# A change to a kernel

A Trainium2 kernel in raw Bass. Each change is traced through the code before it is run; then its result is given, and at the end why.

## The inputs

From the reference program:

~~~python
kernel_name = 'mk_adj_ffn_d2_adj_r2_13e86f'
~~~

The reference program's inputs, by name, type and shape:

~~~text
x: float32 [128, 128, 128]
adj: int32 [128, 128]
L0_gnn_W: float32 [128, 128]
L0_gnn_a: float32 [256, 1]
L0_ffn_gamma: float32 [128]
L0_ffn_beta: float32 [128]
L0_ffn_Wr: float32 [128, 8]
L0_ffn_br: float32 [8]
L0_ffn_W1: float32 [8, 128, 256]
L0_ffn_b1: float32 [8, 256]
L0_ffn_W2: float32 [8, 256, 128]
L0_ffn_b2: float32 [8, 128]
L1_gnn_W: float32 [128, 128]
L1_gnn_a: float32 [256, 1]
L1_ffn_router_w: float32 [32, 128]
L1_ffn_router_b: float32 [32]
L1_ffn_W1: float32 [32, 128, 32]
L1_ffn_b1: float32 [32, 32]
L1_ffn_W2: float32 [32, 32, 128]
L1_ffn_b2: float32 [32, 128]
~~~

## The kernel

This version passes the check below. Parts that the changes do not touch are left out, as marked.

~~~python
from contextlib import ExitStack
import concourse.bass as bass
from concourse import mybir
F32 = mybir.dt.float32
F32R = mybir.dt.float32r
BF16 = mybir.dt.bfloat16
I32 = mybir.dt.int32
U32 = mybir.dt.uint32
ALU = mybir.AluOpType
ACT = mybir.ActivationFunctionType
AX = mybir.AxisListType
P = 128
NGRAPH = 128
G = 4
T = G * P
NGROUP = NGRAPH // G
E0, H0 = 8, 256
C0 = H0 // P
E1, H1 = 32, 32
NCH = E1 * H1 // P
SLOTS = 8
assert E0 == SLOTS and NCH == SLOTS
# ... lines 23 to 31 stand in the diff
        self.n = 2 * j + (p - lag)
        self.fixed = isinstance(j, int)
    @property
    def par(self):
        return (self.p - self.lag) % 2
    @property
    def half(self):
        return self.j + (self.p - self.lag) // 2
    def live(self):
        return not self.fixed or 0 <= self.n < NGROUP
    def before(self, k):
        return At(self.j, self.p, self.lag + k)
    def count(self, per, k):
        if not self.fixed:
            return per * self.n + k
        if self.n < 0:
            return None
        return per * NGROUP if self.n >= NGROUP else per * self.n + k
def program(nc, x, adj, W_0, a_0, gamma, beta, Wr, br, W1_0, b1_0, W2_0, b2_0,
            W_1, a_1, rw, rb, W1_1, b1_1, W2_1, b2_1, out):
    ctx = ExitStack()
    with ctx:
        def sb(name, shape, dt=F32):
            return ctx.enter_context(nc.sbuf_tensor(name, shape, dt))
# ... lines 56 to 58 left out
        def sem(name):
            if name not in sems:
                sems[name] = ctx.enter_context(nc.semaphore(name))
            return sems[name]
        def after(eng, name, g, per=1, k=1):
            v = g.count(per, k)
            if v is not None:
                eng.wait_ge(sem(name), v)
# ... lines 67 to 71 left out
        Wg = [sb(f"Wg{l}", [P, P + 1]) for l in range(2)]
# ... lines 73 to 79 left out
        wr_sb = sb("wr_sb", [P, E0])
        brow = sb("brow", [P, E0])
        rw_row = sb("rw_row", [E1, P])
        rwT = sb("rwT", [P, E1])
        rbrow = sb("rbrow", [P, E1])
        iota_i = sb("iota_i", [P, E1], I32)
        iota = sb("iota", [P, E1])
# ... lines 87 to 94 left out
        v1hi = sb("v1hi", [P, E1 * H1], F32R)
        v1lo = sb("v1lo", [P, E1 * H1], F32R)
        v2hi = sb("v2hi", [P, NCH, P], F32R)
        v2lo = sb("v2lo", [P, NCH, P], F32R)
# ... lines 99 to 126 stand in the diff
        top = {k: sb(f"top{k}", [P, G, 8]) for k in "CF"}
        idx = {k: sb(f"idx{k}", [P, G, 8], U32) for k in "CF"}
        idf = {k: sb(f"idf{k}", [P, G, 2]) for k in "CF"}
        dif = sb("dif", [P, G])
        th = sb("th", [P, G])
# ... lines 132 to 136 left out
        wT = [sb(f"wT{p}", [64, T], F32R) for p in range(2)]
        wb = [sb(f"wb{s}", [P, T]) for s in range(2)]
        x1n = sb("x1n", [P, G, P])
        ohc = sb("ohc", [P, G, 3 * E1])
        ohT = [sb(f"ohT{p}", [3 * E1, T], F32R) for p in range(2)]
        with ExitStack() as early:
            def raw(name, shape, dt=F32):
# ... lines 144 to 151 left out
            selraw = raw("selraw", [96, E1 * H1])
            selhi = raw("selhi", [96, E1 * H1], F32R)
            arow = raw("arow", [P, 2, 2, P])
            wprod = raw("wprod", [P, 2, 2, P])
# ... lines 156 to 161 stand in the diff
        rhi = [sb(f"rhi{s}", [P, T], F32R) for s in range(2)]
        rlo = [sb(f"rlo{s}", [P, T], F32R) for s in range(2)]
        ym = [sb(f"ym{s}", [P, T]) for s in range(2)]
# ... lines 165 to 168 left out
        OB = pb("O")
        TP0 = pb("TP0")
        TP1 = pb("TP1")
        HB = pb("H")
        SB = pb("S")
        TPB = dict(A=TP0, B=TP0, C=TP0, E=TP1, F=TP1)
        def g4(t):
            return t[:, :].rearrange("p (g f) -> p g f", g=G)
        def each(body):
            def run(eng, *a):
                for i in range(FIRST):
                    body(i // 2, i % 2)
                with eng.Fori(FIRST // 2, NGROUP // 2) as j:
                    for p in range(2):
                        body(j, p)
# ... lines 184 to 191 stand in the diff
            else:
                after(eng, "d_l2", g.before(1), E0, E0 + s - 1)
# ... lines 194 to 199 left out
        xg = x.rearrange("(n g) t f -> n t g f", g=G)
# ... lines 201 to 203 left out
        def _(sp):
            def const(dst, src):
                sp.dma_start(dst, src).then_inc(sem("const_in"), 16)
# ... lines 207 to 223 left out
                const(c2raw[32 * r:32 * r + 32, :], b2_1)
            const(b2row[:, :], b2_0)
# ... lines 226 to 237 stand in the diff
                    sp.dma_start(og[g.n], fin[g.par][:, :, :]).then_inc(sem(f"stored{g.par}"), 16)
            body(sp)
            for p in range(2):
                sp.wait_ge(sem(f"stored{p}"), 16 * (NGROUP // 2))
        @block.gpsimd
        def _(pool):
# ... lines 244 to 254 left out
            pool.iota(iota_i[:, :], pattern=[[1, E1]], base=0, channel_multiplier=0).then_inc(sem("iota"), 1)
            pool.wait_ge(sem("b1_in"), 32)
            pool.wait_ge(sem("masked"), 1)
            pool.wait_ge(sem("iota"), 1)
# ... lines 259 to 264 left out
            def rstd(k, g):
# ... lines 266 to 269 left out
                if k != "C":
                    after(pool, f"xn{k}", g.before(1))
                    pool.tensor_tensor(rs[k][:, :], ve[k][:, :], neghalf[:, :], ALU.pow).then_inc(sem(f"rstd{k}"), 1)
# ... lines 273 to 281 left out
                pool.tensor_scalar(c[1], c[2], EPS, None, ALU.add).then_inc(sem("second"), 1)
# ... lines 283 to 285 left out
                after(pool, f"xn{k}", g.before(1))
                pool.tensor_tensor(rs[k][:, :], c[0], c[3], ALU.mult).then_inc(sem(f"rstd{k}"), 1)
            @each
# ... lines 289 to 306 stand in the diff
                        if e >= 2:
                            after(pool, "ysum", g, SLOTS - 1, e - 1)
                        to = acc[g.par]
                        pool.tensor_tensor(to[:, :], to[:, :], ym[e % 2][:, :], ALU.add).then_inc(sem("ysum"), 1)
            body(pool)
        @block.scalar
        def _(act):
            def xT_out(k, g):
                after(act, f"xn_ps{k}", g)
                if k in "AE":
                    after(act, f"s_ps{k}", g.before(1))
                    act.activation(xnT[k][:, :], TPB[k][:, :], ACT.Copy).then_inc(sem(f"xnT{k}"), 1)
                    return
                after(act, f"lg_ps{k}", g.before(1))
                after(act, f"xlo{k}", g.before(1))
                user, n = ("d_l1", E0 * C0) if k == "C" else ("m_l1", NCH)
                if k == "C":
                    act.activation(xnT[k][:, :], TPB[k][:, :], ACT.Identity, scale=gcol[:, 0:1], bias=bcol[:, 0:1])
                    after(act, user, g.before(2), n, n)
                    act.activation(xhi[k][g.par][:, :], TPB[k][:, :], ACT.Identity, scale=gcol[:, 0:1],
                                   bias=bcol[:, 0:1]).then_inc(sem(f"xnT{k}"), 1)
                else:
                    act.activation(xnT[k][:, :], TPB[k][:, :], ACT.Copy)
                    after(act, user, g.before(2), n, n)
# ... lines 331 to 344 stand in the diff
                    if g.live():
                        after(act, f"score{src}", g)
                        after(act, f"pr_ps{k}", g.before(1))
                        after(act, f"rsum{k}", g.before(1))
                        act.activation(pr[k][:, :, :], sc[src][:, :, :], ACT.Exp).then_inc(sem(f"pr{k}"), 1)
# ... lines 350 to 357 stand in the diff
                for s in range(SLOTS):
                    g = at["D"]
                    if g.live():
                        for c in range(C0):
# ... lines 362 to 367 left out
                            act.activation(hid[s % 2][c][:, :], ZB[c][:, :], ACT.Gelu,
                                           bias=b1col[:, n:n + 1]).then_inc(sem("gelu"), 1)
# ... lines 370 to 375 stand in the diff
                        else:
                            after(act, "ym", g.before(1), E0, E0 + s - 1)
                        act.activation(wb[s % 2][:, :], ZB[0][:, :], ACT.Copy).then_inc(sem("wb"), 1)
# ... lines 379 to 384 left out
                    if s == 0 and g.live():
                        after(act, "m_l2", g, NCH, NCH)
                        after(act, "out_ps", g.before(1))
# ... lines 388 to 420 stand in the diff
                            after(act, "m_l2", g.before(2), NCH, NCH)
                            act.activation(ohT[g.par][:, :], TP0[0:3 * E1, :], ACT.Copy).then_inc(sem("ohT"), 1)
            body(act)
        @block.vector
        def _(dve):
# ... lines 426 to 459 left out
            dve.wait_ge(sem("iota"), 1)
# ... lines 461 to 471 left out
            dve.tensor_copy(b1col[:, :], TP0[:, E1:E1 + E0 * C0]).then_inc(sem("cols"), 1)
            dve.wait_ge(sem("cols"), 1)
            def stats(k, g, xin):
                for n in range(G):
                    last = dve.bn_stats(st[k][:, n, :], xin[:, n, :])
                last.then_inc(sem(f"stats{k}"), 1)
# ... lines 478 to 480 left out
                for n in range(G):
                    last = dve.bn_aggr(mv[k][:, n, :], st[k][:, n, :])
                last.then_inc(sem(f"moments{k}"), 1)
            def norm(k, g, xin):
                after(dve, f"rstd{k}", g)
                after(dve, f"xn_ps{k}", g.before(1))
                for n in range(G):
# ... lines 488 to 501 stand in the diff
                                         ALU.max).then_inc(sem(f"leaky{k}"), 1)
                after(dve, f"leaky{k}", g)
                dve.reduce_max(em[k][:, :], sc[k][:, :, :], AX.X).then_inc(sem(f"rowmax{k}"), 1)
                after(dve, f"rowmax{k}", g)
                dve.tensor_tensor(sc[k][:, :, :], sc[k][:, :, :], em[k][:, :].unsqueeze(2).broadcast_to([P, G, P]),
                                  ALU.subtract).then_inc(sem(f"score{k}"), 1)
            def row_sums(k, g):
                after(dve, f"pr{k}", g)
                dve.reduce_sum(rsum[k][:, :], pr[k][:, :, :], AX.X).then_inc(sem(f"rsum{k}"), 1)
                after(dve, f"rsum{k}", g)
                after(dve, f"z{k}", g.before(1))
                dve.reciprocal(rinv[k][:, :], rsum[k][:, :]).then_inc(sem(f"rinv{k}"), 1)
            def attended(k, g):
                after(dve, f"rinv{k}", g)
                after(dve, f"att_ps{k}", g)
                if k == "B":
                    after(dve, "x1a", g.before(1))
                dve.tensor_tensor(z[k][:, :, :], g4(HB), rinv[k][:, :].unsqueeze(2).broadcast_to([P, G, P]),
                                  ALU.mult).then_inc(sem(f"z{k}"), 1)
                after(dve, f"z{k}", g)
            def logits(k, g, bias, n):
                after(dve, f"lg_ps{k}", g)
                dve.tensor_tensor(lg[k][:, :, :], SB[:, 0:G * n].rearrange("p (g e) -> p g e", g=G),
                                  bias[:, :].unsqueeze(1).broadcast_to([P, G, n]), ALU.add).then_inc(sem(f"lg{k}"), 1)
                started(dve)
                after(dve, f"lg{k}", g)
                for q in range(G):
                    last = dve.max(top[k][:, q, :], lg[k][:, q, :])
                last.then_inc(sem(f"top{k}"), 1)
                started(dve)
                after(dve, f"top{k}", g)
                for q in range(G):
                    last = dve.max_index(idx[k][:, q, :], top[k][:, q, :], lg[k][:, q, :])
                last.then_inc(sem(f"idx{k}"), 1)
                after(dve, f"idx{k}", g)
                dve.tensor_copy(idf[k][:, :, :], idx[k][:, :, 0:2]).then_inc(sem(f"idf{k}"), 1)
            @each
            def body(j, p):
# ... lines 540 to 564 stand in the diff
                    if g.live():
                        after(dve, "d_l2", g, E0, e + 1)
                        after(dve, "wb", g, E0, e + 1)
                        if e == 0:
                            after(dve, "y_ps", g.before(2))
                            to = acc[g.par]
                        else:
                            to = ym[e % 2]
                            if e >= 3:
                                after(dve, "ysum", g, SLOTS - 1, e - 2)
                            else:
                                after(dve, "ysum", g.before(1), SLOTS - 1, SLOTS - 1 + min(e - 2, 0))
                        dve.scalar_tensor_tensor(to[:, :], YB[:, :], b2col[:, e:e + 1], wb[e % 2][:, :], ALU.add,
                                                 ALU.mult).then_inc(sem("ym"), 1)
                    if M.live():
                        after(dve, "relu", M, NCH, s + 1)
                        m2_done(dve, M, s)
                        dve.scalar_tensor_tensor(rlo[s % 2][:, :], ZB[1][:, :], 0.0,
# ... lines 583 to 608 stand in the diff
                            dve.scalar_tensor_tensor(x3[F.par][:, :, :], z["F"][:, :, :], 0.0, x2[F.par][:, :, :], ALU.max,
                                                     ALU.add).then_inc(sem("x3"), 1)
                            after(dve, "x3", F)
                            stats("F", F, x3[F.par])
                        if E.live():
# ... lines 614 to 639 stand in the diff
                            dve.tensor_tensor(dif[:, :], top["C"][:, :, 0], top["C"][:, :, 1], ALU.subtract).then_inc(sem("dif"), 1)
                            after(dve, "idfC", C)
                            for n in range(2):
# ... lines 643 to 663 stand in the diff
                            dve.tensor_scalar(w01[:, 1, :], th[:, :], -0.5, 0.5, ALU.mult, ALU.add).then_inc(sem("w01"), 1)
# ... lines 665 to 670 left out
                            dve.tensor_tensor(wgt[:, :, :], ohw[:, 0, :, :], ohw[:, 1, :, :], ALU.add).then_inc(sem("wgt"), 1)
                            after(dve, "wgt", C)
                            after(dve, "wT_ps", C.before(1))
                            dve.tensor_copy(wcat[:, :, 0:E0].bitcast(F32R), wgt[:, :, :]).then_inc(sem("whi"), 1)
# ... lines 675 to 684 stand in the diff
            pe.wait_ge(sem("ident"), 1)
            pe.wait_ge(sem("const_in"), 16 * NCONST)
            pe.transpose(TP0[:, 0:E1], rw_row[:, :], ident[0:E1, 0:E1])
# ... lines 688 to 692 left out
            def turn(bank, src, done, n=P):
                for q in range(G):
                    last = pe.transpose(bank[0:n, q * P:(q + 1) * P], src[:, q, :], ident[:, :])
                last.then_inc(sem(done), 1)
# ... lines 697 to 714 stand in the diff
                    last = pe.matmul(HB[:, q * P:(q + 1) * P], prT[k][:, q * P:(q + 1) * P], hg[src][g.par][:, q, 0:P],
                                     start=(q == 0), stop=(q == G - 1), skip_group_check=True)
                last.then_inc(sem(f"att_ps{k}"), 1)
            def route(k, g, w, n):
                after(pe, f"xnT{k}", g)
                for q in range(G):
                    last = pe.matmul(SB[:, q * n:(q + 1) * n], xnT[k][:, q * P:(q + 1) * P], w[:, :],
                                     start=(q == 0), stop=(q == G - 1), skip_group_check=True)
                last.then_inc(sem(f"lg_ps{k}"), 1)
            @each
            def body(j, p):
                at = {k: At(j, p, lag) for k, lag in LAG.items()}
                A, B, C, D, E, F, M, O = (at[k] for k in "ABCDEFMO")
                def split(out_, w_hi, w_lo, k, g, stop, done):
# ... lines 729 to 731 left out
                    last = pe.matmul(out_[:, :], w_hi, lo[:, :], start=False, stop=stop)
# ... lines 733 to 745 left out
                def second_layer(g, e):
# ... lines 747 to 755 left out
                    for c in range(C0):
                        after(pe, f"hlo{c}", g, E0, e + 1)
# ... lines 758 to 776 stand in the diff
                    after(pe, "rlo", g, NCH, c + 1)
                    pe.matmul(OB[:, :], v2hi[:, c, :], rhi[c % 2][:, :], start=(c == 0), stop=False)
                    pe.matmul(OB[:, :], v2lo[:, c, :], rhi[c % 2][:, :], start=False, stop=False)
                    last = pe.matmul(OB[:, :], v2hi[:, c, :], rlo[c % 2][:, :], start=False, stop=False)
                    if c == NCH - 1:
                        last = pe.matmul(OB[:, :], c2[:, :], ohT[g.par][0:2 * E1, :], start=False, stop=True)
                    last.then_inc(sem("m_l2"), 1)
                for s in range(SLOTS):
                    if D.live():
                        if s == 0:
                            after(pe, "xloC", D)
                        for c in range(C0):
# ... lines 789 to 791 left out
                            split(ZB[c], w1hi[:, w], w1lo[:, w], "C", D, True, "d_l1")
# ... lines 793 to 798 stand in the diff
                        z_free(0, s, 1)
                        pe.matmul(ZB[0][:, :], spread[:, s * P:(s + 1) * P], wT[D.par][:, :], start=True,
                                  stop=True).then_inc(sem("wb_ps"), 1)
                    if M.live():
                        if s == 0:
                            after(pe, "xloF", M)
                            after(pe, "ohT", M)
                        z_free(1, s, 1)
                        w = slice(s * P, (s + 1) * P)
# ... lines 808 to 897 stand in the diff
                    if g.live():
# ... lines 899 to 917 left out
~~~

## The check

Each version is built for the chip and then run in the instruction-level simulator with its race detector on. The run must end, and the outputs must be finite and agree with the reference within bounds. A version can fail by a data race, a semaphore race, a deadlock, NaN or inf, wrong values, a read of memory that it has not written, or a refusal by the build. The simulator fills memory that was never written with NaN and refuses most reads of bytes that still belong to an earlier tile.

## Change 1, to the kernel above

~~~diff
--- before.py
+++ after.py
@@ -23,9 +23,9 @@
 EPS = 1e-5
 SLOPE = (0.2, 0.01)
 MASKED = -1e30
-LAG = dict(A=0, B=1, C=2, D=3, E=4, F=5, M=6, O=7)
+LAG = dict(A=0, a=1, B=2, C=3, D=4, E=5, e=6, F=7, M=8, O=9)
 NITER = NGROUP + LAG["O"]
-FIRST = 10
+FIRST = 12
 class At:
     def __init__(self, j, p, lag):
         self.j, self.p, self.lag = j, p, lag
@@ -99,28 +99,28 @@
         c2 = sb("c2", [64, P], F32R)
         sel = sb("sel", [96, E1 * H1], F32R)
         x0 = [sb(f"x0_{p}", [P, G, P]) for p in range(2)]
+        x0k = [sb(f"x0k_{p}", [P, G, P]) for p in range(2)]
         x1 = [sb(f"x1_{p}", [P, G, P]) for p in range(2)]
         x2 = [sb(f"x2_{p}", [P, G, P]) for p in range(2)]
         x3 = [sb(f"x3_{p}", [P, G, P]) for p in range(2)]
-        fin = [sb(f"fin{p}", [P, G, P]) for p in range(2)]
         st = {k: sb(f"st{k}", [P, G, 6]) for k in "ACEF"}
         mv = {k: sb(f"mv{k}", [P, G, 2]) for k in "ACEF"}
         ve = {k: sb(f"ve{k}", [P, G]) for k in "ACEF"}
         rs = {k: sb(f"rs{k}", [P, G]) for k in "ACEF"}
         v2t = sb("v2t", [P, 4, G])
-        xn = {k: sb(f"xn{k}", [P, G, P]) for k in "ACEF"}
+        xn = {k: sb(f"xn{k}", [P, G, P]) for k in "AE"}
+        xn["C"], xn["F"] = xn["A"], xn["E"]
         xnT = {k: sb(f"xnT{k}", [P, T]) for k in "ACEF"}
-        hg = {k: [sb(f"hg{k}{p}", [P, G, P + 1]) for p in range(2)] for k in "AE"}
-        tt = dict.fromkeys("AE", sb("tt", [P, G, P]))
+        hg = {k: [sb(f"hg{k}{p}", [P, G, P]) for p in range(2)] for k in "AE"}
+        s1 = {k: sb(f"s1{k}", [P, G]) for k in "AE"}
+        tt = {k: sb(f"tt{k}", [P, G, P]) for k in "AE"}
         em = {k: sb(f"em{k}", [P, G]) for k in "AE"}
         sc = {k: sb(f"sc{k}", [P, G, P]) for k in "AE"}
         pr = {k: sb(f"pr{k}", [P, G, P]) for k in "BF"}
-        prT = {k: sb(f"prT{k}", [P, T]) for k in "BF"}
         rsum = {k: sb(f"rsum{k}", [P, G]) for k in "BF"}
         rinv = {k: sb(f"rinv{k}", [P, G]) for k in "BF"}
         z = {k: sb(f"z{k}", [P, G, P]) for k in "BF"}
         zneg = sb("zneg", [P, G, P])
-        eneg = sb("eneg", [P, G, P])
         xhi = {k: [sb(f"xhi{k}{p}", [P, T], F32R) for p in range(2)] for k in "CF"}
         xlo = {k: [sb(f"xlo{k}{p}", [P, T], F32R) for p in range(2)] for k in "CF"}
         lg = {"C": sb("lgC", [P, G, E0]), "F": sb("lgF", [P, G, E1])}
@@ -156,6 +156,8 @@
             adj_i = raw("adj_i", [P, P], I32)
             adj_f = raw("adj_f", [P, P])
             adj_m = raw("adj_m", [P, 2, P])
+        prT = {k: sb(f"prT{k}", [P, T]) for k in "BF"}
+        fin = [sb(f"fin{p}", [P, G, P]) for p in range(2)]
         hid = [[sb(f"hid{s}{c}", [P, T]) for c in range(C0)] for s in range(2)]
         hhi = [[sb(f"hhi{s}{c}", [P, T], F32R) for c in range(C0)] for s in range(2)]
         hlo = [[sb(f"hlo{s}{c}", [P, T], F32R) for c in range(C0)] for s in range(2)]
@@ -184,8 +186,11 @@
                 for i in range(NGROUP, NITER):
                     body(i // 2, i % 2)
             return run
-        def h3():
-            return HB[:, 0:(G - 1) * (P + 1)].rearrange("p (g f) -> p g f", g=G - 1)
+        def h3(k):
+            return (HB if k == "A" else TP1)[:, 0:(G - 1) * (P + 1)].rearrange("p (g f) -> p g f", g=G - 1)
+        def h4(k):
+            n = "AE".index(k) * (P + 1)
+            return TP0[:, n:n + P + 1]
         def l2_done(eng, g, s):
             if s >= 2:
                 after(eng, "d_l2", g, E0, s - 1)
@@ -226,12 +231,19 @@
             for r in range(2):
                 sp.dma_start(selraw[32 * r:32 * r + 32, :].rearrange("e (f h) -> e f h", f=E1),
                              b1_1.rearrange("e (u h) -> e u h", u=1).broadcast_to([E1, E1, H1])).then_inc(sem("b1_in"), 16)
+            def load(g):
+                sp.dma_start(x0[g.par][:, :, :], xg[g.n]).then_inc(sem(f"x0_in{g.par}"), 16)
             @each
             def body(j, p):
                 g = At(j, p, LAG["A"])
                 if g.live():
+                    load(g)
+                g = At(j, p, LAG["a"])
+                if g.live():
+                    after(sp, "xnA", g)
                     after(sp, "x1", g.before(2))
-                    sp.dma_start(x0[g.par][:, :, :], xg[g.n]).then_inc(sem(f"x0_in{g.par}"), 16)
+                    sp.dma_start(x0k[g.par][:, :, :], x0[g.par][:, :, :]).then_inc(sem(f"kept{g.par}"), 16)
+                    sp.wait_ge(sem(f"kept{g.par}"), 16 * (g.half + 1))
                 g = At(j, p, LAG["O"])
                 if g.live():
                     after(sp, "fin", g)
@@ -289,18 +301,15 @@
             def body(j, p):
                 at = {k: At(j, p, lag) for k, lag in LAG.items()}
                 for s in range(SLOTS):
-                    if s == 2 and at["C"].live():
-                        rstd("C", at["C"])
-                    if s == 3:
-                        for k in "FEA":
-                            if at[k].live():
-                                rstd(k, at[k])
                     g = at["D"]
                     if g.live():
                         after(pool, "hhi1", g, E0, s + 1)
                         l2_done(pool, g, s)
                         pool.tensor_tensor(hlo[s % 2][1][:, :], hid[s % 2][1][:, :], hhi[s % 2][1][:, :].bitcast(F32),
                                            ALU.subtract).then_inc(sem("hlo1"), 1)
+                    for k, slot in (("C", 2), ("F", 4), ("E", 5), ("A", 6)):
+                        if s == slot and at[k].live():
+                            rstd(k, at[k])
                     g, e = (at["D"].before(1), SLOTS - 1) if s == 0 else (at["D"], s - 1)
                     if g.live() and e >= 1:
                         after(pool, "ym", g, SLOTS, e + 1)
@@ -331,14 +340,14 @@
                     act.activation(xhi[k][g.par][:, :], TPB[k][:, :], ACT.Copy).then_inc(sem(f"xnT{k}"), 1)
             def h_out(k, g):
                 after(act, f"h_ps{k}", g)
+                after(act, f"s1{k}", g)
                 after(act, f"att_ps{'B' if k == 'A' else 'F'}", g.before(2))
-                after(act, f"raw{k}", g.before(2))
-                act.activation(hg[k][g.par][:, 0:G - 1, :], h3(), ACT.Copy)
-                act.activation(hg[k][g.par][:, G - 1, :], TPB[k][:, 0:P + 1], ACT.Copy).then_inc(sem(f"h{k}"), 1)
+                act.activation(hg[k][g.par][:, 0:G - 1, :], h3(k)[:, :, 0:P], ACT.Copy)
+                act.activation(hg[k][g.par][:, G - 1, :], h4(k)[:, 0:P], ACT.Copy).then_inc(sem(f"h{k}"), 1)
             def prT_out(k, g):
                 after(act, f"pr_ps{k}", g)
                 after(act, f"att_ps{k}", g.before(1))
-                act.activation(prT[k][:, :], TPB[k][:, :], ACT.Copy).then_inc(sem(f"prT{k}"), 1)
+                act.activation(prT[k][:, :], TP1[:, :], ACT.Copy).then_inc(sem(f"prT{k}"), 1)
             def exps(at):
                 for k, src in (("F", "E"), ("B", "A")):
                     g = at[k]
@@ -350,8 +359,7 @@
                 g = at["C"]
                 if g.live():
                     after(act, "zneg", g)
-                    after(act, "x1", g.before(1))
-                    act.activation(eneg[:, :, :], zneg[:, :, :], ACT.Exp).then_inc(sem("eneg"), 1)
+                    act.activation(zneg[:, :, :], zneg[:, :, :], ACT.Exp).then_inc(sem("eneg"), 1)
             @each
             def body(j, p):
                 at = {k: At(j, p, lag) for k, lag in LAG.items()}
@@ -370,6 +378,8 @@
                         after(act, "gelu", g, E0 * C0, C0 * s + 1)
                         l2_done(act, g, s)
                         act.activation(hhi[s % 2][0][:, :], hid[s % 2][0][:, :], ACT.Copy).then_inc(sem("hhi0"), 1)
+                        after(act, "gelu", g, E0 * C0, C0 * s + 2)
+                        act.activation(hhi[s % 2][1][:, :], hid[s % 2][1][:, :], ACT.Copy).then_inc(sem("hhi1"), 1)
                         after(act, "wb_ps", g, E0, s + 1)
                         if s >= 2:
                             after(act, "ym", g, E0, s - 1)
@@ -388,33 +398,31 @@
                         act.activation(oT[:, :], OB[:, :], ACT.Relu).then_inc(sem("oT"), 1)
                     if s == 0:
                         exps(at)
-                    if s == 1 and at["F"].live():
+                    if s == 1:
+                        for k in "ae":
+                            if at[k].live():
+                                h_out(k.upper(), at[k])
+                    if s == 2 and at["F"].live():
                         prT_out("F", at["F"])
-                    if s == 3 and at["C"].live():
-                        xT_out("C", at["C"])
                     if s == 4:
-                        if at["F"].live():
-                            xT_out("F", at["F"])
-                        if at["A"].live():
-                            xT_out("A", at["A"])
-                    if s == 5:
                         if at["C"].live():
-                            after(act, "dif", at["C"])
-                            act.activation(th[:, :], dif[:, :], ACT.Tanh, scale=0.5).then_inc(sem("tanh"), 1)
+                            xT_out("C", at["C"])
                         if at["B"].live():
                             prT_out("B", at["B"])
-                        if at["E"].live():
-                            xT_out("E", at["E"])
-                    if s == 6 and at["A"].live():
-                        h_out("A", at["A"])
+                    if s == 5 and at["F"].live():
+                        xT_out("F", at["F"])
+                    if s == 6 and at["C"].live():
+                        after(act, "dif", at["C"])
+                        act.activation(th[:, :], dif[:, :], ACT.Tanh, scale=0.5).then_inc(sem("tanh"), 1)
                     if s == 7:
+                        for k in "AE":
+                            if at[k].live():
+                                xT_out(k, at[k])
                         g = at["C"]
                         if g.live():
                             after(act, "wT_ps", g)
                             after(act, "wb_ps", g.before(2), E0, E0)
                             act.activation(wT[g.par][:, :], TP0[0:64, :], ACT.Copy).then_inc(sem("wT"), 1)
-                        if at["E"].live():
-                            h_out("E", at["E"])
                         g = at["F"]
                         if g.live():
                             after(act, "oh_ps", g)
@@ -488,14 +496,18 @@
                     last = dve.tensor_scalar(xn[k][:, n, :], xin[:, n, :], mv[k][:, n, 0:1], rs[k][:, n:n + 1],
                                              ALU.subtract, ALU.mult)
                 last.then_inc(sem(f"xn{k}"), 1)
+            def raw_scores(k, g):
+                after(dve, f"h_ps{k}", g)
+                after(dve, f"raw{k}", g.before(1))
+                dve.tensor_copy(s1[k][:, 0:G - 1], h3(k)[:, :, P])
+                dve.tensor_copy(s1[k][:, G - 1:G], h4(k)[:, P:P + 1]).then_inc(sem(f"s1{k}"), 1)
+                after(dve, f"s1{k}", g)
+                after(dve, f"s_ps{k}", g)
+                after(dve, f"leaky{k}", g.before(1))
+                dve.tensor_tensor(tt[k][:, :, :], g4(SB), s1[k][:, :].unsqueeze(2).broadcast_to([P, G, P]),
+                                  ALU.add).then_inc(sem(f"raw{k}"), 1)
             def scores(k, g):
                 l = "AE".index(k)
-                after(dve, f"h{k}", g)
-                after(dve, f"s_ps{k}", g)
-                other = g.before(-4) if k == "E" else g.before(5)
-                after(dve, "leakyA" if k == "E" else "leakyE", other)
-                dve.tensor_tensor(tt[k][:, :, :], g4(SB), hg[k][g.par][:, :, P:P + 1].broadcast_to([P, G, P]),
-                                  ALU.add).then_inc(sem(f"raw{k}"), 1)
                 after(dve, f"raw{k}", g)
                 after(dve, f"pr{'B' if k == 'A' else 'F'}", g.before(1))
                 dve.scalar_tensor_tensor(sc[k][:, :, :], tt[k][:, :, :], SLOPE[l], tt[k][:, :, :], ALU.mult,
@@ -540,25 +552,21 @@
                 at = {k: At(j, p, lag) for k, lag in LAG.items()}
                 A, B, C, D, E, F, M, O = (at[k] for k in "ABCDEFMO")
                 for s in range(SLOTS):
-                    if s == 3:
-                        if C.live():
-                            norm("C", C, x1n)
-                        if F.live():
-                            norm("F", F, x3[F.par])
-                    if s == 4:
-                        if A.live():
-                            norm("A", A, x0[A.par])
-                        if E.live():
-                            norm("E", E, x2[E.par])
+                    if s == 3 and C.live():
+                        after(dve, "xn_psA", A.before(1))
+                        norm("C", C, x1n)
+                    if s == 5 and F.live():
+                        after(dve, "xn_psE", E.before(1))
+                        norm("F", F, x3[F.par])
+                    if s == 6 and E.live():
+                        after(dve, "xn_psF", F)
+                        norm("E", E, x2[E.par])
+                    if s == 7 and A.live():
+                        after(dve, "xn_psC", C)
+                        norm("A", A, x0[A.par])
                     if D.live():
-                        after(dve, "gelu", D, E0 * C0, C0 * s + 2)
+                        after(dve, "hhi0", D, E0, s + 1)
                         l2_done(dve, D, s)
-                        if s >= 2:
-                            after(dve, "hlo1", D, E0, s - 1)
-                        else:
-                            after(dve, "hlo1", D.before(1), E0, E0 + s - 1)
-                        dve.tensor_copy(hhi[s % 2][1][:, :], hid[s % 2][1][:, :]).then_inc(sem("hhi1"), 1)
-                        after(dve, "hhi0", D, E0, s + 1)
                         dve.tensor_tensor(hlo[s % 2][0][:, :], hid[s % 2][0][:, :], hhi[s % 2][0][:, :].bitcast(F32),
                                           ALU.subtract).then_inc(sem("hlo0"), 1)
                     g, e = (D.before(1), SLOTS - 1) if s == 0 else (D, s - 1)
@@ -583,26 +591,33 @@
                                                  rhi[s % 2][:, :].bitcast(F32), ALU.max,
                                                  ALU.subtract).then_inc(sem("rlo"), 1)
                     if s == 1:
+                        for k in "ae":
+                            if at[k].live():
+                                raw_scores(k.upper(), at[k])
                         if C.live():
                             after(dve, "x1c", C.before(1))
-                            dve.scalar_tensor_tensor(x1n[:, :, :], z["B"][:, :, :], 0.0, x0[C.par][:, :, :], ALU.max,
+                            dve.wait_ge(sem(f"kept{C.par}"), 16 * (C.half + 1))
+                            dve.scalar_tensor_tensor(x1n[:, :, :], z["B"][:, :, :], 0.0, x0k[C.par][:, :, :], ALU.max,
                                                      ALU.add).then_inc(sem("x1a"), 1)
                             after(dve, "x1a", C)
                             after(dve, "eneg", C)
-                            dve.scalar_tensor_tensor(x1n[:, :, :], eneg[:, :, :], 1.0, x1n[:, :, :],
+                            dve.scalar_tensor_tensor(x1n[:, :, :], zneg[:, :, :], 1.0, x1n[:, :, :],
                                                      ALU.subtract, ALU.add).then_inc(sem("x1"), 1)
                             after(dve, "x1", C)
                             stats("C", C, x1n)
-                        if F.live():
-                            row_sums("F", F)
-                        if B.live():
-                            row_sums("B", B)
                     if s == 2:
                         if O.live():
                             after(dve, "out_ps", O)
                             if O.before(2).live():
                                 dve.wait_ge(sem(f"stored{O.par}"), 16 * O.half)
                             dve.tensor_tensor(fin[O.par][:, :, :], g4(TP0), x3[O.par][:, :, :], ALU.add).then_inc(sem("fin"), 1)
+                        if F.live():
+                            row_sums("F", F)
+                        if B.live():
+                            row_sums("B", B)
+                        if at["a"].live():
+                            scores("A", at["a"])
+                    if s == 3:
                         if F.live():
                             attended("F", F)
                             after(dve, "fin", F.before(2))
@@ -614,26 +629,21 @@
                             after(dve, "y_ps", E)
                             after(dve, "x3", E.before(2))
                             dve.tensor_tensor(x2[E.par][:, :, :], g4(TP0), x1[E.par][:, :, :], ALU.add).then_inc(sem("x2"), 1)
+                    if s == 4:
+                        if E.live():
                             after(dve, "x2", E)
                             stats("E", E, x2[E.par])
                         if C.live():
                             after(dve, "x2", C.before(2))
                             dve.tensor_copy(x1[C.par][:, :, :], x1n[:, :, :]).then_inc(sem("x1c"), 1)
-                    if s == 3:
-                        if C.live():
                             after(dve, "xnTC", C)
                             after(dve, "d_l1", C.before(2), E0 * C0, E0 * C0)
                             dve.tensor_tensor(xlo["C"][C.par][:, :], xnT["C"][:, :], xhi["C"][C.par][:, :].bitcast(F32),
                                               ALU.subtract).then_inc(sem("xloC"), 1)
+                    if s == 5:
                         if A.live():
                             dve.wait_ge(sem(f"x0_in{A.par}"), 16 * (A.half + 1))
                             stats("A", A, x0[A.par])
-                    if s == 4:
-                        if F.live():
-                            after(dve, "xnTF", F)
-                            after(dve, "m_l1", F.before(2), NCH, NCH)
-                            dve.tensor_tensor(xlo["F"][F.par][:, :], xnT["F"][:, :], xhi["F"][F.par][:, :].bitcast(F32),
-                                              ALU.subtract).then_inc(sem("xloF"), 1)
                         if C.live():
                             logits("C", C, brow, E0)
                             after(dve, "tanh", C.before(1))
@@ -643,21 +653,21 @@
                                 dve.tensor_tensor(oh2[:, n, :, :], iota[:, 0:E0].unsqueeze(1).broadcast_to([P, G, E0]),
                                                   idf["C"][:, :, n:n + 1].broadcast_to([P, G, E0]),
                                                   ALU.is_equal).then_inc(sem("oh2"), 1)
-                    if s == 5 and F.live():
-                        logits("F", F, rbrow, E1)
-                        after(dve, "idfF", F)
-                        after(dve, "oh_ps", F.before(1))
-                        for r in range(3):
-                            op = ALU.not_equal if r == 2 else ALU.is_equal
-                            last = dve.tensor_tensor(ohc[:, :, r * E1:(r + 1) * E1],
-                                                     iota[:, :].unsqueeze(1).broadcast_to([P, G, E1]),
-                                                     idf["F"][:, :, 0:1].broadcast_to([P, G, E1]), op)
-                        last.then_inc(sem("ohc"), 1)
                     if s == 6:
-                        if B.live():
-                            attended("B", B)
-                            after(dve, "eneg", B.before(1))
-                            dve.tensor_scalar(zneg[:, :, :], z["B"][:, :, :], 0.0, None, ALU.min).then_inc(sem("zneg"), 1)
+                        if F.live():
+                            after(dve, "xnTF", F)
+                            after(dve, "m_l1", F.before(2), NCH, NCH)
+                            dve.tensor_tensor(xlo["F"][F.par][:, :], xnT["F"][:, :], xhi["F"][F.par][:, :].bitcast(F32),
+                                              ALU.subtract).then_inc(sem("xloF"), 1)
+                            logits("F", F, rbrow, E1)
+                            after(dve, "idfF", F)
+                            after(dve, "oh_ps", F.before(1))
+                            for r in range(3):
+                                op = ALU.not_equal if r == 2 else ALU.is_equal
+                                last = dve.tensor_tensor(ohc[:, :, r * E1:(r + 1) * E1],
+                                                         iota[:, :].unsqueeze(1).broadcast_to([P, G, E1]),
+                                                         idf["F"][:, :, 0:1].broadcast_to([P, G, E1]), op)
+                            last.then_inc(sem("ohc"), 1)
                         if C.live():
                             after(dve, "tanh", C)
                             dve.tensor_scalar(w01[:, 0, :], th[:, :], 0.5, 0.5, ALU.mult, ALU.add)
@@ -675,10 +685,13 @@
                             after(dve, "whi", C)
                             dve.tensor_tensor(wcat[:, :, 32:32 + E0], wgt[:, :, :], wcat[:, :, 0:E0],
                                               ALU.subtract).then_inc(sem("wcat"), 1)
-                        if A.live():
-                            scores("A", A)
-                    if s == 7 and E.live():
-                        scores("E", E)
+                    if s == 7:
+                        if B.live():
+                            attended("B", B)
+                            after(dve, "x1", B.before(1))
+                            dve.tensor_scalar(zneg[:, :, :], z["B"][:, :, :], 0.0, None, ALU.min).then_inc(sem("zneg"), 1)
+                        if at["e"].live():
+                            scores("E", at["e"])
             body(dve)
         @block.tensor
         def _(pe):
@@ -697,18 +710,19 @@
             def rows(k, g):
                 after(pe, f"xn{k}", g)
                 turn(TPB[k], xn[k], f"xn_ps{k}")
-            def front(k, g, zB):
+            def front_h(k, g):
                 l = "AE".index(k)
                 after(pe, f"xnT{k}", g)
+                for q in range(G):
+                    to = h3(k)[:, q, :] if q < G - 1 else h4(k)
+                    last = pe.matmul(to, xnT[k][:, q * P:(q + 1) * P], Wg[l][:, :], start=(q in (0, G - 1)),
+                                     stop=(q >= G - 2), skip_group_check=True)
+                last.then_inc(sem(f"h_ps{k}"), 1)
+            def front_s(k, g):
+                l = "AE".index(k)
                 pe.matmul(SB[:, :], wa2rep[l][:, :], xnT[k][:, :], start=True, stop=False)
                 pe.matmul(g4(SB), identb[:, :], mask[l][:, :].unsqueeze(1).broadcast_to([P, G, P]), start=False,
                           stop=True).then_inc(sem(f"s_ps{k}"), 1)
-                after(pe, "zB", zB)
-                for q in range(G):
-                    to = h3()[:, q, :] if q < G - 1 else TPB[k][:, 0:P + 1]
-                    last = pe.matmul(to, xnT[k][:, q * P:(q + 1) * P], Wg[l][:, :], start=(q in (0, G - 1)),
-                                     stop=(q >= G - 2), skip_group_check=True)
-                last.then_inc(sem(f"h_ps{k}"), 1)
             def attend(k, src, g):
                 after(pe, f"prT{k}", g)
                 for q in range(G):
@@ -758,19 +772,16 @@
                         last = pe.matmul(YB[:, :], w2hi[:, C0 * e + c, :], hlo[e % 2][c][:, :], start=False,
                                          stop=(c == C0 - 1))
                     last.then_inc(sem("d_l2"), 1)
-                def tp0_free():
-                    for name, g in (("fin", O), ("x2", E), ("xnTC", C), ("xnTA", A), ("prTB", B), ("hA", A), ("wT", C),
-                                    ("ohT", F)):
-                        after(pe, name, g.before(1))
-                def tp1_free():
-                    for name, g in (("prTF", F), ("xnTF", F), ("xnTE", E), ("hE", E)):
-                        after(pe, name, g.before(1))
-                def h_free():
-                    for name, g in (("zF", F), ("zB", B), ("hA", A), ("hE", E)):
-                        after(pe, name, g.before(1))
-                def s_free():
-                    for name, g in (("lgC", C), ("lgF", F), ("rawA", A), ("rawE", E)):
-                        after(pe, name, g.before(1))
+                users = {
+                    "TP0": (("hA", at["a"]), ("hE", at["e"]), ("fin", O), ("x2", E), ("xnTC", C), ("xnTA", A), ("wT", C),
+                            ("ohT", F)),
+                    "TP1": (("hE", at["e"]), ("prTF", F), ("prTB", B), ("xnTF", F), ("xnTE", E)),
+                    "H": (("hA", at["a"]), ("zF", F), ("zB", B)),
+                    "S": (("rawA", at["a"]), ("rawE", at["e"]), ("lgC", C), ("lgF", F)),
+                }
+                def free(bank, n):
+                    for m, (name, g) in enumerate(users[bank]):
+                        after(pe, name, g if m < n else g.before(1))
                 def second_chunk(g, c):
                     if c == 0:
                         after(pe, "oT", g.before(1))
@@ -793,6 +804,22 @@
                     g, e = (D.before(1), SLOTS - 1) if s == 0 else (D, s - 1)
                     if g.live():
                         second_layer(g, e)
+                    if s == 1:
+                        a, b = at["a"], at["e"]
+                        if a.live():
+                            free("H", 0)
+                            free("TP0", 0)
+                            front_h("A", a)
+                            free("S", 0)
+                            front_s("A", a)
+                        if b.live():
+                            free("TP1", 0)
+                            for m, (name, g) in enumerate(users["TP0"]):
+                                if m != 0:
+                                    after(pe, name, g.before(1))
+                            front_h("E", b)
+                            free("S", 1)
+                            front_s("E", b)
                     if D.live():
                         if s == 0:
                             after(pe, "wT", D)
@@ -808,90 +835,62 @@
                         zb = ZB[1]
                         split(zb, v1hi[:, w], v1lo[:, w], "F", M, False, None)
                         pe.matmul(zb[:, :], sel[:, w], ohT[M.par][:, :], start=False, stop=True).then_inc(sem("m_l1"), 1)
-                    if s == 1:
+                    if s == 2:
+                        if F.live():
+                            free("TP1", 1)
+                            after(pe, "prF", F)
+                            turn(TP1, pr["F"], "pr_psF")
                         if O.live():
                             after(pe, "oT", O)
-                            tp0_free()
+                            free("TP0", 2)
                             for q in range(G):
                                 last = pe.transpose(TP0[:, q * P:(q + 1) * P], oT[:, q * P:(q + 1) * P], ident[:, :])
                             last.then_inc(sem("out_ps"), 1)
+                    if s == 3:
                         if F.live():
-                            tp1_free()
-                            after(pe, "prF", F)
-                            turn(TP1, pr["F"], "pr_psF")
-                    if s == 2:
-                        if F.live():
-                            h_free()
+                            free("H", 1)
                             attend("F", "E", F)
                         if E.live():
-                            tp0_free()
-                            after(pe, "fin", O)
+                            free("TP0", 3)
                             after(pe, "ysum", E, SLOTS - 1, SLOTS - 1)
                             for q in range(G):
                                 last = pe.transpose(TP0[:, q * P:(q + 1) * P], acc[E.par][:, q * P:(q + 1) * P], ident[:, :])
                             last.then_inc(sem("y_ps"), 1)
-                    if s == 3 and C.live():
-                        tp0_free()
-                        after(pe, "fin", O)
-                        after(pe, "x2", E)
-                        rows("C", C)
                     if s == 4:
+                        if C.live():
+                            free("TP0", 4)
+                            rows("C", C)
+                        if B.live():
+                            free("TP1", 2)
+                            after(pe, "prB", B)
+                            turn(TP1, pr["B"], "pr_psB")
+                    if s == 5:
                         if F.live():
-                            tp1_free()
-                            after(pe, "prTF", F)
+                            free("TP1", 3)
                             rows("F", F)
+                        if C.live():
+                            free("S", 2)
+                            route("C", C, wr_sb, E0)
+                    if s == 6:
+                        if F.live():
+                            free("S", 3)
+                            route("F", F, rwT, E1)
+                        if B.live():
+                            free("H", 2)
+                            attend("B", "A", B)
+                    if s == 7:
+                        if E.live():
+                            free("TP1", 4)
+                            rows("E", E)
                         if A.live():
-                            tp0_free()
-                            after(pe, "xnTC", C)
+                            free("TP0", 5)
                             rows("A", A)
                         if C.live():
-                            s_free()
-                            route("C", C, wr_sb, E0)
-                    if s == 5:
-                        if F.live():
-                            s_free()
-                            after(pe, "lgC", C)
-                            route("F", F, rwT, E1)
-                        if B.live():
-                            tp0_free()
-                            after(pe, "xnTC", C)
-                            after(pe, "xnTA", A)
-                            after(pe, "prB", B)
-                            turn(TP0, pr["B"], "pr_psB")
-                        if E.live():
-                            tp1_free()
-                            after(pe, "prTF", F)
-                            after(pe, "xnTF", F)
-                            rows("E", E)
-                    if s == 6:
-                        if B.live():
-                            h_free()
-                            after(pe, "zF", F)
-                            attend("B", "A", B)
-                        if A.live():
-                            s_free()
-                            after(pe, "lgC", C)
-                            after(pe, "lgF", F)
-                            tp0_free()
-                            after(pe, "prTB", B)
-                            front("A", A, B)
-                    if s == 7:
-                        if C.live():
-                            tp0_free()
-                            after(pe, "prTB", B)
-                            after(pe, "hA", A)
+                            free("TP0", 6)
                             after(pe, "wcat", C)
                             turn(TP0, wcat, "wT_ps", 96)
-                        if E.live():
-                            after(pe, "rawA", A)
-                            after(pe, "lgF", F)
-                            after(pe, "hA", A)
-                            front("E", E, B)
                         if F.live():
-                            after(pe, "hA", A)
-                            after(pe, "wT", C)
-                            tp0_free()
-                            after(pe, "prTB", B)
+                            free("TP0", 7)
                             after(pe, "ohc", F)
                             turn(TP0, ohc, "oh_ps", 3 * E1)
                     g, c = (M.before(1), NCH - 1) if s == 0 else (M, s - 1)
~~~

### Trace

1. Hunks, in order.
- LAG gains stages a and e, the other lags but A's grow, and FIRST becomes 12.
- `x0k`, `s1` and a second `tt` appear. `eneg` goes, `xn` C/F alias A/E, and `hg` loses a column. `prT` and `fin` move behind the early scope.
- `h3`/`h4` place h(A) in HB plus TP0[0:129], and h(E) in TP1 plus TP0[129:258].
- SP: unguarded `load`, then an SBUF copy into `x0k` on `kept{par}`.
- Pool: rstd slots move.
- ACT: `h_out`, `prT_out` through TP1, in-place exp, `hhi1` moved to ACT, slots reordered.
- DVE: `raw_scores` split from `scores`, norms moved, x1 from `x0k`, slots reordered.
- PE: `front_h`/`front_s`, the `users`/`free` tables, a new s == 1 block, slots reordered.

2. LAG and FIRST. At i=12 stage O has n=3 and O.before(2) has n=1, so no dynamic count goes negative. The tail runs to i=40, where O has n=31. `live()` and the cap in `count` cover it. Closed.

3. Space, per partition. x0k +4096, tt +2048, s1 +32; eneg -2048, two xn -4096, hg -64. The net is -32 bytes. prT and fin still count in the late total and leave the early one. Closed. Their aliasing of early raws follows `hid`, and prT is written only after chains through PE, DVE and the Pool rstd. The setup lines that would settle every raw are left out.

4. Does `load(g)` overwrite x0 still being read? load(n) follows, in SP order, the stage-a part for n-2, which did `after(sp, "xnA", g)` and waited `kept` to 16*(half+1). The readers of x0[par], stats, norm and the copy, are then done. SP at i waits x1(i-3), made at iteration i s=1, so there is no cycle. Closed.

5. xn aliasing. norm C waits `xn_psA` of i-1; norm A waits `xn_psC` of the current C, turned at PE s=4. The F/E pair does likewise with `xn_psE` and `xn_psF`. In-place zneg: ACT writes it at s=0 and DVE reads after `eneg`; the next write at s=7 waits `x1` of B.before(1), which is that C group. Closed.

6. Moved Pool and ACT work. `hhi1` now waits gelu C0*s+2 on ACT, and Pool's hlo1 waits hhi1. The old DVE wait on hlo1 guarded reuse of hhi[s%2][1]. Its replacement is `l2_done(act, g, s)`, which for s >= 2 requires d_l2 to have consumed the older slot, and PE's second layer consumes the matching hlo. The exact hlo1 wait on PE is printed, `after(pe, f"hlo{c}", g, E0, e + 1)`, before the matmul that reads hlo.

7. TP0 sharing between h4(A) and h4(E). The E branch waits over users["TP0"] with `if m != 0`, so it skips the current hA. Can PE write TP0[129:258] while TP0[0:129] is read? The bytes differ but the bank is the same, and the Trainium skill's PSUM page makes bank × quadrant the unit of collision. For ACT with D live: at s=1 ACT waits D's slot-1 `wb_ps` before `h_out`, and PE issues that matmul after the whole s == 1 block, so ACT's read follows the E write. For DVE: the two `s1A` copies are tiny and follow h_psA, whereas PE has two 512-column matmuls and three 129-column ones before h4(E). Nothing formally orders that DVE read of TP0 column 128 before the write. This is a possible bank conflict, dependent on schedule, from i=6 on.

8. The s == 1 block and cross-engine cycles. PE order at s=1: D's d_l1 split, second_layer(e=0), the new block, then wb_ps for s=1, then the M split and the matmul that increments `m_l1`. Inside the block, E does `free("S", 1)`; users["S"][0] is ("rawA", at["a"]) and 0 < 1, so PE waits for the current group's rawA.
- Who increments rawA? DVE, in `raw_scores`, under `if s == 1:`.
- What stands before it on DVE at s=1? hlo0, ym, then `if M.live(): after(dve, "relu", M, NCH, s + 1)`, and rlo reading ZB[1].

9. By hand.
- i=0..5: e is not live, so in the s == 1 block PE never waits on the current rawA.
- i=6: a=5, e=0, D=2, M=-2. DVE skips the M block. Its ym for e=0 needs wb of slot 0, made at s=0, and d_l2 from PE's second_layer before the block. It reaches raw_scores A, rawA becomes 6, and PE continues.
- i=7: M=-1, the same.
- i=8: a=7, e=2, D=4, M=0. At s=1 DVE waits relu >= 8*0+2 = 2. The second relu belongs to M slot 1 and must take ZB[1], whose value is produced by `split(zb, v1hi[:, w], ...)` and the `m_l1` matmul for s=1. PE issues these only after the s == 1 block. PE is in the block at `free("S", 1)`, waiting rawA >= 8, while rawA stands at 7 because DVE has not passed the M block.

10. Can anything break the cycle? The relu instruction on ACT is in left-out lines. Could ACT reach the second relu without m_l1 of slot 1? DVE forms rlo as max(ZB[1],0) minus rhi[s%2], with relu as its only printed wait for that ZB[1] data, so relu must stand for the slot's m_l1. ACT is itself held at s=1 by the printed `after(act, "wb_ps", g, E0, s + 1)`, with wb_ps also behind the PE block. Was the cycle absent before? There PE's front A ran at s=6 after that slot's m_l1, and DVE's scores A followed its own M block at s=6. The cycle is therefore new: PE waits DVE (rawA), DVE waits ACT (relu), ACT waits PE (m_l1 and wb_ps).

11. Remaining places. PE s=2..7: pr F, O's output transposes, attend F, y, C rows, pr B, F rows, routes, attend B, E and A rows, and the wcat and ohc turns. Each waits values made at the same or an earlier slot: xnF at DVE s=5 before logits C, lgC at s=5 before route F at s=6, tanh at ACT s=6 after dif at DVE s=5, rstdA at Pool s=6 before norm A at s=7. These close.

12. Weighing. The cycle of steps 8 to 10 holds on every schedule at i=8, the first iteration with M, a and e all live. The TP0 sharing of step 7 comes earlier, at i=6, but needs an overlap of a very short DVE read with a late PE write, or a detector that flags unordered same-bank accesses on disjoint bytes. The forecast is a hang: PE on rawA, DVE on relu, ACT on wb_ps or m_l1, with the bank conflict as the second candidate.

Verdict before the run: it deadlocks (chance of passing: 4 in 100).

### Result

The version failed with a data race.

~~~text
PsumBankConflict: PSUM bank conflict (core 0): DVE READ(TP0) and the earlier PE WRITE(TP0) both use PSUM bank 4, partitions 0-31, and nothing orders them: the earlier instruction is PE instruction #370 and engine DVE is only synchronized with PE instructions through #364.
Prior Instruction I-9100 :  PE Matmult out=[dt.float32@TP0_set+129:[[512, 128], [1, 129]]] in=[dt.float32@Wg1_set:[[129, 128], [1, 129]], dt.float32@xnTE_set+384:[[512, 128], [1, 128]]] start_tensor_calc=True stop_tensor_calc=True tile_size=(128, 128) tile_position=(0, 0)  update:S[h_psE]++1
Current Instruction I-4884 : DVE TensorCopy out=[dt.float32@s1A_set+3:[[4, 128], [1, 1]]] in=[dt.float32@TP0_set+128:[[512, 128], [1, 1]]]  update:S[s1A]++1
~~~

## Trying a fix

Step 7 found it: I-9100 is `front_h("E", b)` filling TP0 from 129, I-4884 the `s1A` copy of TP0 column 128. `m != 0` drops the current hA, which ACT signals after s1A. Restoring it needs the s == 1 block after `m_l1`, also breaking the cycle of steps 8 to 10.

~~~diff
--- before.py
+++ after.py
@@ -805,20 +805,4 @@
                     if g.live():
                         second_layer(g, e)
-                    if s == 1:
-                        a, b = at["a"], at["e"]
-                        if a.live():
-                            free("H", 0)
-                            free("TP0", 0)
-                            front_h("A", a)
-                            free("S", 0)
-                            front_s("A", a)
-                        if b.live():
-                            free("TP1", 0)
-                            for m, (name, g) in enumerate(users["TP0"]):
-                                if m != 0:
-                                    after(pe, name, g.before(1))
-                            front_h("E", b)
-                            free("S", 1)
-                            front_s("E", b)
                     if D.live():
                         if s == 0:
@@ -836,4 +820,18 @@
                         split(zb, v1hi[:, w], v1lo[:, w], "F", M, False, None)
                         pe.matmul(zb[:, :], sel[:, w], ohT[M.par][:, :], start=False, stop=True).then_inc(sem("m_l1"), 1)
+                    if s == 1:
+                        a, b = at["a"], at["e"]
+                        if a.live():
+                            free("H", 0)
+                            free("TP0", 0)
+                            front_h("A", a)
+                            free("S", 0)
+                            front_s("A", a)
+                        if b.live():
+                            free("TP1", 0)
+                            free("TP0", 1)
+                            front_h("E", b)
+                            free("S", 1)
+                            front_s("E", b)
                     if s == 2:
                         if F.live():
~~~

`free("TP0", 1)` puts both current reads of TP0, by DVE and ACT, before the E write. The waits on hA and rawA now follow PE's slot-1 `wb_ps` and `m_l1`, so ACT and DVE can reach `h_out` and `raw_scores`. No count or space changes. The risk is a wait in a left-out line, or a later fault in the reordered slots that the early stop hid; the printed waits of later slots close. Chance of passing: 85 in 100.

The patched version passed the check.

The run confirms that the patched version is ordered and ends; it was not run on a chip. `free("TP0", 1)` cures the bank fault, and gives up the overlap of the h(E) matmuls with A's s1 copies. Moving the s == 1 block puts the h matmuls behind slot 1's `wb_ps` and `m_l1`. No run tested either hunk alone, and the cycle itself was never seen to hang.

## Why change 1 failed

The deciding rule is in the message and the Trainium skill's PSUM page: two engines conflict by bank × quadrant, even on disjoint columns. That page measured a TensorE write against a VectorE read as an error with wrong data, so an overlap would harm a chip too. In the original kernel, PE waited `after(pe, "hA", A)` before `front("E", E, B)`, and DVE took the score column from `hg` in SBUF.

The trace in hindsight. Step 7 found the exact pair and bank, and then step 12 ranked it below the cycle. It leaned on "the two `s1A` copies are tiny" and doubted that a detector would flag disjoint bytes. The detector asks whether a wait orders the accesses, not how long they take, and in the run the PE write even came first. Since i=6 precedes i=8, the conflict had to rank first.

Step 7 also missed a second pairing in TP0: ACT's `h_out` for A waits s1A but not s1E, so it could read TP0 while DVE copies s1E. In the patched version h(E), and so that copy, comes after hA, which closes this pair too.

Steps 8 to 10 look sound by the printed waits, though the relu instruction and its wait stand in left-out lines, and no run showed the cycle. The patched version lacks it, because PE issues slot 1's `wb_ps` and `m_l1` before it waits for hA and rawA.

To carry over. When a change packs two results into one PSUM bank, check that waits order every access to it by one engine against every access by another, one way or the other, reads against reads included, by bank × quadrant and not by column. Rank such an unordered pair by its iteration, not by how briefly it could overlap.
